# A change to a kernel

A Trainium2 kernel in Tile for eight cores. Each change is traced through the code before it is run; then its result is given, and at the end why.

## The inputs

From the reference program:

~~~python
kernel_name = 'mk_flamingo_gated_d1_seqx_r4_c52141'
~~~

The reference program's inputs, by name, type and shape, before any split over the cores:

~~~text
x: bfloat16 [8, 256, 512]
ctx_512: bfloat16 [8, 256, 128]
g_xattn: bfloat16 [1]
g_ffn: bfloat16 [1]
L0_ffn_gate_w: bfloat16 [1408, 512]
L0_ffn_up_w: bfloat16 [1408, 512]
L0_ffn_down_w: bfloat16 [512, 1408]
L0_ffn_gate_s: bfloat16 [1408]
L0_ffn_up_s: bfloat16 [1408]
L0_ffn_down_s: bfloat16 [512]
~~~

## The kernel

This version passes the check below.

~~~python
import concourse.bass as bass
from concourse import mybir
from concourse.libnrt import (
    PhysicalAddress,
    get_dma_mask_from_physical,
    logical_to_physical_core_id,
)
F32 = mybir.dt.float32
BF16 = mybir.dt.bfloat16
ALU = mybir.AluOpType
AF = mybir.ActivationFunctionType
ENG = mybir.EngineType
BRANCH = (ENG.PE, ENG.Activation, ENG.DVE, ENG.Pool, ENG.SP)
N_CORES = 8
GROUPS = [list(range(N_CORES))]
EPS = 1e-5
NT = 11
K_NORM2 = 170.0
def input_shard_spec():
    cores = ("core_a", "core_b", "hbm")
    return {
        "x": (cores, None, None),
        "ctx_512": (cores, None, None),
    }
def kernel(tc, ins, outs):
    nc = tc.nc
    x, ctx = ins["x"], ins["ctx_512"]
    gw, uw, dw = ins["L0_ffn_gate_w"], ins["L0_ffn_up_w"], ins["L0_ffn_down_w"]
    gs, us, ds = ins["L0_ffn_gate_s"], ins["L0_ffn_up_s"], ins["L0_ffn_down_s"]
    out = outs[0]
    with (
        tc.tile_pool(name="one", bufs=1) as one,
        tc.tile_pool(name="work", bufs=2) as work,
        tc.tile_pool(name="small", bufs=4) as small,
        tc.tile_pool(name="pp", bufs=3) as pp,
        tc.tile_pool(name="psc", bufs=2, space=bass.MemoryType.PSUM) as psc,
        tc.tile_pool(name="pgu", bufs=2, space=bass.MemoryType.PSUM) as pgu,
        tc.tile_pool(name="pm", bufs=2, space=bass.MemoryType.PSUM) as pm,
    ):
        x_sb = one.tile([128, 2, 512], BF16, name="x_sb")
        ctx_sb = one.tile([128, 2, 8, 16], BF16, name="ctx_sb")
        s_rows = one.tile([2 * NT, 128], BF16, name="s_rows")
        s_col = one.tile([128, 2 * NT], F32, name="s_col")
        h_col = one.tile([128, NT], F32, name="h_col")
        c_col = one.tile([128, NT], F32, name="c_col")
        ds_row = one.tile([128, 512], BF16, name="ds_row")
        ds_tg = one.tile([128, 512], BF16, name="ds_tg")
        g_t = one.tile([128, 4, NT * 128], BF16, name="g_t")
        u_t = one.tile([128, 4, NT * 128], BF16, name="u_t")
        d_t = one.tile([128, NT, 512], BF16, name="d_t")
        d_s = one.tile([128, NT, 512], BF16, name="d_s")
        g_in = one.tile([128, 2], BF16, name="g_in")
        tg_x = one.tile([128, 1], F32, name="tg_x")
        sq = one.tile([128, 16, 16], F32, name="sq")
        norm2 = one.tile([128, 16], F32, name="norm2")
        too_long = one.tile([128, 16], BF16, name="too_long")
        flag = one.tile([1, 1], mybir.dt.int32, name="flag")
        tg = one.tile([128, 2], F32, name="tg")
        ones = one.tile([128, 128], BF16, name="ones")
        ident = one.tile([128, 128], BF16, name="ident")
        neg_half = one.tile([128, 1], F32, name="neg_half")
        v_aug = one.tile([128, 2, 8, 17], BF16, name="v_aug")
        knat = one.tile([128, 2, 4 * 144], BF16, name="knat")
        km = one.tile([128, 4, 2, 128], BF16, name="km")
        recv = [
            one.tile([128, 8, n], BF16, name=f"recv{i}") for i, n in enumerate((512, 256, 256))
        ]
        class LayerNorm:
            def __init__(self, name, chunks):
                self.name, self.chunks = name, chunks
                self.st = small.tile([128, chunks, 6], F32, name=f"st_{name}", tag="st")
            def stats(self, i, src):
                nc.vector.bn_stats(self.st[:, i], src)
            def aggregate(self):
                self.mv = small.tile([128, 2], F32, name=f"mv_{self.name}", tag="mv")
                self.ve = small.tile([128, 1], F32, name=f"ve_{self.name}", tag="ve")
                nc.vector.bn_aggr(self.mv[:], self.st[:])
                nc.vector.tensor_scalar(self.ve[:], self.mv[:, 1:2], EPS, None, ALU.add)
            def rstd(self):
                self.rs = small.tile([128, 1], F32, name=f"rs_{self.name}", tag="rs")
                nc.gpsimd.tensor_tensor(self.rs[:], self.ve[:], neg_half[:], ALU.pow)
            def apply(self, dst, src):
                nc.vector.tensor_scalar(
                    dst, src, self.mv[:, 0:1], self.rs[:, 0:1], ALU.subtract, ALU.mult
                )
        kps, qt = {}, {}
        def bank(shape, dtype, name):
            whole = pm.tile([128, 512 if dtype == F32 else 1024], dtype, name=name, tag="m")
            n = 1
            for d in shape[1:]:
                n *= d
            flat = whole[0 : shape[0], 0:n]
            if len(shape) == 2:
                return flat
            dims = "abc"[: len(shape) - 1]
            sizes = {d: e for d, e in zip(dims[1:], shape[2:])}
            return flat.rearrange(f"p ({' '.join(dims)}) -> p {' '.join(dims)}", **sizes)
        def keys_transposed(half):
            kps[half] = bank([128, 2, 2, 128], BF16, f"kps{half}")
            for j in range(2):
                for t in range(2):
                    lo = 128 * (2 * half + j)
                    nc.tensor.transpose(kps[half][:, j, t], knat[:, t, lo : lo + 128], ident[:])
        sc_of, p_of, pv_of, x1_of, ln_of = {}, {}, {}, {}, {}
        def unit(i):
            return i // 8, (i % 8) // 2, i % 2
        def scores(i):
            s, j, t = unit(i)
            sc_of[i] = psc.tile([128, 2, 4, 128], F32, name=f"sc{i}", tag="sc")
            for h in range(2):
                rows = slice(64 * h, 64 * (h + 1))
                nc.tensor.matmul(
                    sc_of[i][:, h], lhsT=km[rows, j, t], rhs=qt[s][rows], start=True, stop=True
                )
        def exponent(i):
            p_of[i] = pp.tile([128, 2, 4, 128], BF16, name=f"p{i}", tag="p")
            nc.scalar.activation(p_of[i][:], sc_of[i][:], AF.Exp, scale=0.25)
        def values(i):
            s, j, t = unit(i)
            if t == 0:
                pv_of[s, j] = bank([128, 8, 17], F32, f"pv{s}{j}")
            for h in range(2):
                for g in range(4):
                    nc.tensor.matmul(
                        pv_of[s, j][:, 4 * h + g], lhsT=p_of[i][:, h, g],
                        rhs=v_aug[:, t, j + 4 * h], start=t == 0 and h == 0 and g == 0,
                        stop=t == 1, skip_group_check=True,
                    )
        def pair(t, j):
            return t.rearrange("p (h j e) -> p h j e", h=2, j=4)[:, :, j]
        def finalize(s, j):
            pv = pv_of[s, j]
            if j == 0:
                x1_of[s] = one.tile([128, 512], F32, name=f"x1_{s}")
                ln_of[s] = LayerNorm(f"f{s}", 8)
            rec = small.tile([128, 8, 1], F32, name=f"rec{s}{j}", tag="rec")
            nc.vector.reciprocal(rec[:], pv[:, :, 16:17])
            at = work.tile([128, 8, 16], F32, name=f"at{s}{j}", tag="at")
            nc.vector.tensor_tensor(
                at[:], pv[:, :, 0:16], rec[:].to_broadcast([128, 8, 16]), ALU.mult
            )
            nc.vector.scalar_tensor_tensor(
                pair(x1_of[s][:], j), at[:].rearrange("p (h g) d -> p h (g d)", h=2), tg_x[:],
                pair(x_sb[:, s], j), ALU.mult, ALU.add,
            )
            pair_stats(s, j)
        def pair_stats(s, j):
            for h in range(2):
                ln_of[s].stats(2 * j + h, pair(x1_of[s][:], j)[:, h])
        def subtract_max():
            q_half = one.tile([128, 2, 2, 4, 128], BF16, name="q_half")
            nc.vector.memset(q_half[:], 0.0)
            for s in range(2):
                for h in range(2):
                    rows = slice(64 * h, 64 * (h + 1))
                    nc.vector.tensor_copy(q_half[rows, s, h], qt[s][rows])
            pv = bank([128, 2, 17], F32, "pvx")
            with tc.For_i(0, 4, name="pairs") as j:
                for s, h, g0 in [(s, h, g0) for s in range(2) for h in range(2) for g0 in (0, 2)]:
                    sn = pgu.tile([128, 2, 256], F32, name=f"sn{s}{h}{g0}", tag="gu")
                    for n in range(2):
                        nc.tensor.matmul(
                            sn[:, n], lhsT=q_half[:, s, h, g0 + n],
                            rhs=km[:, bass.ds(j, 1)].rearrange("p c t k -> p (c t k)"),
                            start=True, stop=True,
                        )
                    top = small.tile([128, 2], F32, name=f"top{s}{h}{g0}", tag="top")
                    nc.vector.tensor_reduce(
                        out=top[:], in_=sn[:], axis=mybir.AxisListType.X, op=ALU.max
                    )
                    bias = small.tile([128, 2], F32, name=f"bias{s}{h}{g0}", tag="bias")
                    nc.vector.tensor_scalar(bias[:], top[:], -0.25, None, ALU.mult)
                    pn = work.tile([128, 2, 256], BF16, name=f"pn{s}{h}{g0}", tag="pn")
                    for n in range(2):
                        nc.scalar.activation(
                            pn[:, n], sn[:, n], AF.Exp, bias=bias[:, n : n + 1], scale=0.25
                        )
                    pt_ps = pgu.tile([128, 2, 2, 128], BF16, name=f"pt_ps{s}{h}{g0}", tag="gu")
                    for n in range(2):
                        for t in range(2):
                            nc.tensor.transpose(
                                pt_ps[:, n, t], pn[:, n, 128 * t : 128 * (t + 1)], ident[:]
                            )
                    pt = work.tile([128, 2, 2, 128], BF16, name=f"pt{s}{h}{g0}", tag="pt")
                    nc.vector.tensor_copy(pt[:], pt_ps[:])
                    for n in range(2):
                        for t in range(2):
                            nc.tensor.matmul(
                                pv[:, n], lhsT=pt[:, n, t],
                                rhs=v_aug[:, t, bass.ds(j + 4 * h, 1)].rearrange("p c e -> p (c e)"),
                                start=t == 0, stop=t == 1,
                            )
                    rec = small.tile([128, 2, 1], F32, name=f"recx{s}{h}{g0}", tag="recx")
                    nc.vector.reciprocal(rec[:], pv[:, :, 16:17])
                    at = work.tile([128, 2, 16], F32, name=f"atx{s}{h}{g0}", tag="atx")
                    nc.vector.tensor_tensor(
                        at[:], pv[:, :, 0:16], rec[:].to_broadcast([128, 2, 16]), ALU.mult
                    )
                    cols = x_sb[:, s, bass.ds(64 * j + (256 * h + 16 * g0), 32)]
                    nc.vector.scalar_tensor_tensor(
                        cols, at[:].rearrange("p h d -> p (h d)"), tg[:, 0:1], cols,
                        ALU.mult, ALU.add,
                    )
            for i in (11, 12):
                nc.scalar.activation(
                    sc_of[i][:].rearrange("p h g q -> p (h g q)"),
                    x_sb[:].rearrange("p s e -> p (s e)"), AF.Copy, scale=0.0,
                )
            nc.vector.memset(qt[1][:], 0.0)
            nc.vector.memset(tg_x[:], 0.0)
            nc.vector.memset(pv_of[1, 1], 1.0)
            for s, pairs in ((0, range(4)), (1, range(1))):
                for j in pairs:
                    nc.vector.tensor_copy(pair(x1_of[s][:], j), pair(x_sb[:, s], j))
                    pair_stats(s, j)
        zq = {}
        def queries_apply(s):
            zq[s] = work.tile([128, 4, 8, 16], BF16, name=f"zq{s}", tag="zq")
            src = x_sb[:, s].rearrange("p (c g d) -> p c g d", c=8, g=4)
            dst = zq[s][:].rearrange("p g c d -> p c g d")
            for g in (slice(0, 2), slice(2, 4)) if s == 0 else (slice(0, 4),):
                lns[s].apply(dst[:, :, g], src[:, :, g])
        def queries_transpose(s):
            qt[s] = one.tile([128, 4, 128], BF16, name=f"qt{s}")
            n = 2 if s == 0 else 4
            for g0 in range(0, 4, n):
                ps = pgu.tile([128, n, 128], BF16, name=f"qps{s}{g0}", tag="gu")
                for g in range(n):
                    nc.tensor.transpose(
                        ps[:, g], zq[s][:, g0 + g].rearrange("p c d -> p (c d)"), ident[:]
                    )
                nc.vector.tensor_copy(qt[s][:, g0 : g0 + n], ps[:])
        with tc.manual_schedule():
            nc.sync.dma_start(out=x_sb[:, 0], in_=x[0, 0:128, :])
            nc.scalar.dma_start(
                out=ctx_sb[:], in_=ctx[0].rearrange("(t p) (k d) -> p t k d", p=128, d=16)
            )
            nc.vector.memset(ones[:], 1.0)
            nc.vector.memset(neg_half[:], -0.5)
            nc.sync.dma_start(out=x_sb[:, 1], in_=x[0, 128:256, :])
            warm = small.tile([128, 1], F32, name="warm", tag="warm")
            nc.scalar.activation(warm[:], neg_half[:], AF.Exp)
            for i in range(3):
                lo, hi = 512 * i, min(512 * (i + 1), NT * 128)
                k0, k1 = 4 * i, min(4 * (i + 1), NT)
                nc.sync.dma_start_transpose(
                    out=d_t[:, k0:k1], in_=dw[:, 128 * k0 : 128 * k1]
                )
                for src, dst in ((gw, g_t), (uw, u_t)):
                    nc.sync.dma_start_transpose(out=dst[:, :, lo:hi], in_=src[lo:hi, :])
            nc.gpsimd.affine_select(
                out=ident[:], in_=ones[:], pattern=[[-1, 128]], compare_op=ALU.is_equal,
                fill=0.0, base=0, channel_multiplier=1,
            )
            for i, name in enumerate(("g_xattn", "g_ffn")):
                nc.gpsimd.dma_start(
                    out=g_in[:, i : i + 1],
                    in_=ins[name][:].unsqueeze(0).to_broadcast([128, 1]),
                )
            nc.gpsimd.dma_start(out=ds_row[:], in_=ds[:].unsqueeze(0).to_broadcast([128, 512]))
            for w, src in enumerate((gs, us)):
                nc.gpsimd.dma_start(
                    out=s_rows[NT * w : NT * (w + 1), :],
                    in_=src.rearrange("(k p) -> k p", p=128),
                )
            nc.vector.memset(knat[:], 0.0)
            nc.vector.memset(v_aug[:, :, :, 16:17], 1.0)
            heat = psc.tile([128, 4, 128], F32, name="heat", tag="sc")
            for i in range(6):
                nc.tensor.matmul(
                    heat[:], lhsT=ones[:], rhs=ones[:].unsqueeze(1).to_broadcast([128, 4, 128]),
                    start=True, stop=True,
                )
            lns = [LayerNorm(f"q{s}", 1) for s in range(2)]
            lns[0].stats(0, x_sb[:, 0])
            for h in range(2):
                nc.vector.tensor_copy(
                    knat[:].rearrange("p t (j e) -> p t j e", e=144)[:, :, :, 64 * h : 64 * h + 16],
                    ctx_sb[:, :, 4 * h : 4 * h + 4],
                )
            lns[0].aggregate()
            lns[0].rstd()
            nc.gpsimd.tensor_copy(v_aug[:, :, :, 0:16], ctx_sb[:])
            for half in range(2):
                keys_transposed(half)
                nc.scalar.copy(km[:, 2 * half : 2 * half + 2], kps[half])
            queries_apply(0)
            queries_transpose(0)
            scores(0)
            exponent(0)
            scores(1)
            nc.scalar.activation(tg[:], g_in[:], AF.Tanh)
            nc.gpsimd.tensor_copy(tg_x[:], tg[:, 0:1])
            nc.gpsimd.tensor_tensor(
                sq[:], ctx_sb[:].rearrange("p t k d -> p (t k) d"),
                ctx_sb[:].rearrange("p t k d -> p (t k) d"), ALU.mult,
            )
            lns[1].stats(0, x_sb[:, 1])
            lns[1].aggregate()
            lns[1].rstd()
            queries_apply(1)
            nc.gpsimd.tensor_scalar(ds_tg[:], ds_row[:], tg[:, 1:2], None, ALU.mult)
            def scale_down(k0, k1):
                for k in range(k0, k1):
                    nc.gpsimd.tensor_tensor(d_s[:, k], d_t[:, k], ds_tg[:], ALU.mult)
            scale_down(0, 5)
            for i in range(8):
                if i:
                    exponent(i)
                scores(i + 2)
                values(i)
                if i % 2:
                    finalize(*unit(i)[:2])
                if i == 2:
                    queries_transpose(1)
                if i == 3:
                    s_ps = pgu.tile([128, 2 * NT], BF16, name="s_ps", tag="gu")
                    nc.tensor.transpose(s_ps[:], s_rows[:], ident[0 : 2 * NT, 0 : 2 * NT])
                    nc.vector.tensor_copy(s_col[:], s_ps[:])
                    nc.vector.tensor_scalar(h_col[:], s_col[:, 0:NT], 0.5, None, ALU.mult)
                    nc.vector.tensor_tensor(c_col[:], h_col[:], s_col[:, NT:], ALU.mult)
                if i == 4:
                    nc.vector.tensor_reduce(
                        out=norm2[:], in_=sq[:], axis=mybir.AxisListType.X, op=ALU.add
                    )
                    nc.vector.tensor_scalar(too_long[:], norm2[:], K_NORM2, None, ALU.is_gt)
                if i == 6:
                    fl_ps = pgu.tile([1, 16], F32, name="fl_ps", tag="gu")
                    nc.tensor.matmul(
                        fl_ps[:], lhsT=ones[:, 0:1], rhs=too_long[:], start=True, stop=True
                    )
                    nc.vector.tensor_reduce(
                        out=flag[:], in_=fl_ps[:], axis=mybir.AxisListType.X, op=ALU.max
                    )
            def gate_up(w, k, b):
                return (g_t, u_t)[w][:, b, 128 * k : 128 * (k + 1)]
            groups = [(s, k, min(k + 2, NT)) for s in range(2) for k in range(0, NT, 2)]
            gu_of, zt_of, zf_of = {}, {}, {}
            hdn = [one.tile([128, NT, 128], BF16, name=f"hdn{s}") for s in range(2)]
            pieces = []
            halves = [slice(256 * n, 256 * (n + 1)) for n in range(2)]
            def normalize(s):
                zf_of[s] = work.tile([128, 512], BF16, name=f"zf{s}", tag="z")
                for cols in halves:
                    ln_of[s].apply(zf_of[s][:, cols], x1_of[s][:, cols])
            def transpose_z(s):
                if s not in zt_of:
                    zt_of[s] = one.tile([128, 4, 128], BF16, name=f"zt{s}")
                for n in range(2):
                    if s == 0:
                        ps = pgu.tile([128, 2, 128], BF16, name=f"zps{s}{n}", tag="gu")
                    else:
                        ps = bank([128, 2, 128], BF16, f"zps{s}{n}")
                    for b in range(2):
                        lo = 128 * (2 * n + b)
                        nc.tensor.transpose(ps[:, b], zf_of[s][:, lo : lo + 128], ident[:])
                    nc.vector.tensor_copy(zt_of[s][:, 2 * n : 2 * n + 2], ps[:])
            def multiply(n, only=None, redo=False):
                s, k0, k1 = groups[n]
                pool, tag = ((pgu, "gu"), (psc, "sc"))[n in (5, 6, 9, 10)]
                if only in (None, 0) and not redo:
                    gu_of[n] = pool.tile([128, 2, 2, 128], F32, name=f"gu{n}", tag=tag)
                for k in range(k0, k1) if only is None else (k0 + only,):
                    for w in range(2):
                        for b in range(4):
                            nc.tensor.matmul(
                                gu_of[n][:, w, k - k0], lhsT=gate_up(w, k, b),
                                rhs=zt_of[s][:, b], start=b == 0, stop=b == 3,
                            )
            def gate(n):
                s, k0, k1 = groups[n]
                th = small.tile([128, 2, 128], F32, name=f"th{n}", tag="th")
                for k in range(k0, k1):
                    nc.scalar.activation(
                        th[:, k - k0], gu_of[n][:, 0, k - k0], AF.Tanh, scale=h_col[:, k : k + 1]
                    )
                w = k1 - k0
                nc.vector.scalar_tensor_tensor(
                    th[:, 0:w], th[:, 0:w], 1.0, gu_of[n][:, 0, 0:w], ALU.add, ALU.mult
                )
                for k in range(k0, k1):
                    nc.vector.scalar_tensor_tensor(
                        hdn[s][:, k], th[:, k - k0], c_col[:, k : k + 1],
                        gu_of[n][:, 1, k - k0], ALU.mult, ALU.mult,
                    )
            def project(s, lo, hi):
                yo = bank([128, hi - lo], F32, f"yo{s}{lo}")
                for k in range(NT):
                    nc.tensor.matmul(
                        yo, lhsT=hdn[s][:, k], rhs=d_s[:, k, lo:hi],
                        start=k == 0, stop=k == NT - 1,
                    )
                o = one.tile([128, hi - lo], BF16, name=f"o{s}{lo}")
                nc.vector.tensor_tensor(o[:], yo, x1_of[s][:, lo:hi], ALU.add)
                pieces.append((s, lo, hi, o))
            ln_of[0].aggregate()
            ln_of[0].rstd()
            scale_down(5, 10)
            normalize(0)
            for i in range(8, 16):
                exponent(i)
                if i >= 13:
                    gate(i - 13)
                if i >= 11:
                    multiply(i - 11)
                if i + 2 < 16:
                    scores(i + 2)
                if i == 9:
                    unsafe = nc.values_load(flag[:], engines=BRANCH, min_val=0, max_val=128)
                values(i)
                if i == 10:
                    transpose_z(0)
                    with tc.If(unsafe > 0, name="long_keys"):
                        subtract_max()
                        ln_of[0].aggregate()
                        ln_of[0].rstd()
                        normalize(0)
                        transpose_z(0)
                if i % 2:
                    finalize(*unit(i)[:2])
            ln_of[1].aggregate()
            ln_of[1].rstd()
            scale_down(10, NT)
            gate(3)
            multiply(5)
            normalize(1)
            gate(4)
            transpose_z(1)
            gate(5)
            multiply(6)
            project(0, 0, 512)
            for n in range(6, 12):
                if n + 1 < 12:
                    multiply(n + 1)
                gate(n)
            project(1, 0, 256)
            project(1, 256, 512)
            with tc.collective(
                replica_groups=GROUPS, shared_outs=[r[:] for r in recv], sems=6
            ) as cc:
                for arm in tc.SwitchCoreId([ENG.Pool, ENG.SP, ENG.Activation], n=256):
                    r = arm.logical % N_CORES
                    base = arm.logical - r
                    par = arm.node_id_4
                    me = arm.pa.phys
                    def phys(q):
                        return logical_to_physical_core_id(base + q, par, trn_type="TRN2")
                    ph0 = phys(0)
                    pa0 = PhysicalAddress.from_phys(ph0, node_id=par)
                    groups = ((1, 4), (4, 8))
                    if r == 0:
                        cc.wait_entry_barrier(synchronizes=[t[:] for t in recv])
                    for i, (s, lo, hi, o) in enumerate(pieces):
                        if r:
                            cc.remote_dma(
                                recv[i][:, r], o[:], remote_sem=cc.sems[2 * i + (r >= 4)],
                                pid=pa0.pnc, routing_id=pa0.rid,
                                dma_engine_mask=get_dma_mask_from_physical(me, ph0),
                            )
                            continue
                        dst = out[:, 128 * s : 128 * (s + 1), lo:hi].rearrange("r p e -> p r e")
                        nc.sync.dma_start(out=dst[:, 0], in_=o[:])
                        for j, (r0, r1) in enumerate(groups):
                            total = sum(
                                get_dma_mask_from_physical(phys(q), ph0).bit_count()
                                for q in range(r0, r1)
                            )
                            cc.wait_inc(cc.sems[2 * i + j], total, acquire=[recv[i][:, r0:r1]])
                            queue = nc.scalar if i and j else nc.sync
                            queue.dma_start(out=dst[:, r0:r1], in_=recv[i][:, r0:r1])
~~~

## The check

Each version is built for the chip and then run in the instruction-level simulator with its race detector on. The run must end, and the outputs must be finite and agree with the reference within bounds. A version can fail by a data race, a semaphore race, a deadlock, NaN or inf, wrong values, a read of memory that it has not written, or a refusal by the build. The simulator fills memory that was never written with NaN and refuses most reads of bytes that still belong to an earlier tile. Tile gives a tile its slot at its first write; tiles of one tag take their slots in the order in which the code first writes them, while other ready work may be reordered; a deadlock over slots is found when the kernel is built.

## Change 1, to the kernel above

~~~diff
--- before.py
+++ after.py
@@ -154,7 +154,7 @@
                 for h in range(2):
                     rows = slice(64 * h, 64 * (h + 1))
                     nc.vector.tensor_copy(q_half[rows, s, h], qt[s][rows])
-            pv = bank([128, 2, 17], F32, "pvx")
+            pv = pv_of[1, 0][:, 0:2]
             with tc.For_i(0, 4, name="pairs") as j:
                 for s, h, g0 in [(s, h, g0) for s in range(2) for h in range(2) for g0 in (0, 2)]:
                     sn = pgu.tile([128, 2, 256], F32, name=f"sn{s}{h}{g0}", tag="gu")
@@ -208,11 +208,11 @@
                 )
             nc.vector.memset(qt[1][:], 0.0)
             nc.vector.memset(tg_x[:], 0.0)
+            nc.vector.memset(pv_of[1, 0], 1.0)
             nc.vector.memset(pv_of[1, 1], 1.0)
-            for s, pairs in ((0, range(4)), (1, range(1))):
-                for j in pairs:
-                    nc.vector.tensor_copy(pair(x1_of[s][:], j), pair(x_sb[:, s], j))
-                    pair_stats(s, j)
+            for j in range(4):
+                nc.vector.tensor_copy(pair(x1_of[0][:], j), pair(x_sb[:, 0], j))
+                pair_stats(0, j)
         zq = {}
         def queries_apply(s):
             zq[s] = work.tile([128, 4, 8, 16], BF16, name=f"zq{s}", tag="zq")
@@ -304,6 +304,10 @@
                 for k in range(k0, k1):
                     nc.gpsimd.tensor_tensor(d_s[:, k], d_t[:, k], ds_tg[:], ALU.mult)
             scale_down(0, 5)
+            nc.vector.tensor_reduce(
+                out=norm2[:], in_=sq[:], axis=mybir.AxisListType.X, op=ALU.add
+            )
+            nc.vector.tensor_scalar(too_long[:], norm2[:], K_NORM2, None, ALU.is_gt)
             for i in range(8):
                 if i:
                     exponent(i)
@@ -319,12 +323,7 @@
                     nc.vector.tensor_copy(s_col[:], s_ps[:])
                     nc.vector.tensor_scalar(h_col[:], s_col[:, 0:NT], 0.5, None, ALU.mult)
                     nc.vector.tensor_tensor(c_col[:], h_col[:], s_col[:, NT:], ALU.mult)
-                if i == 4:
-                    nc.vector.tensor_reduce(
-                        out=norm2[:], in_=sq[:], axis=mybir.AxisListType.X, op=ALU.add
-                    )
-                    nc.vector.tensor_scalar(too_long[:], norm2[:], K_NORM2, None, ALU.is_gt)
-                if i == 6:
+                if i == 3:
                     fl_ps = pgu.tile([1, 16], F32, name="fl_ps", tag="gu")
                     nc.tensor.matmul(
                         fl_ps[:], lhsT=ones[:, 0:1], rhs=too_long[:], start=True, stop=True
@@ -357,7 +356,7 @@
                     nc.vector.tensor_copy(zt_of[s][:, 2 * n : 2 * n + 2], ps[:])
             def multiply(n, only=None, redo=False):
                 s, k0, k1 = groups[n]
-                pool, tag = ((pgu, "gu"), (psc, "sc"))[n in (5, 6, 9, 10)]
+                pool, tag = ((pgu, "gu"), (psc, "sc"))[n in (3, 4, 7, 8, 11)]
                 if only in (None, 0) and not redo:
                     gu_of[n] = pool.tile([128, 2, 2, 128], F32, name=f"gu{n}", tag=tag)
                 for k in range(k0, k1) if only is None else (k0 + only,):
@@ -369,6 +368,19 @@
                             )
             def gate(n):
                 s, k0, k1 = groups[n]
+                if s:
+                    si = small.tile([128, 2, 128], F32, name=f"si{n}", tag="th")
+                    for k in range(k0, k1):
+                        nc.scalar.activation(
+                            si[:, k - k0], gu_of[n][:, 0, k - k0], AF.Silu,
+                            scale=s_col[:, k : k + 1],
+                        )
+                    for k in range(k0, k1):
+                        nc.vector.scalar_tensor_tensor(
+                            hdn[s][:, k], si[:, k - k0], s_col[:, NT + k : NT + k + 1],
+                            gu_of[n][:, 1, k - k0], ALU.mult, ALU.mult,
+                        )
+                    return
                 th = small.tile([128, 2, 128], F32, name=f"th{n}", tag="th")
                 for k in range(k0, k1):
                     nc.scalar.activation(
@@ -399,10 +411,8 @@
             normalize(0)
             for i in range(8, 16):
                 exponent(i)
-                if i >= 13:
-                    gate(i - 13)
-                if i >= 11:
-                    multiply(i - 11)
+                if i in (13, 15):
+                    gate((i - 13) // 2)
                 if i + 2 < 16:
                     scores(i + 2)
                 if i == 9:
@@ -416,16 +426,23 @@
                         ln_of[0].rstd()
                         normalize(0)
                         transpose_z(0)
-                if i % 2:
-                    finalize(*unit(i)[:2])
+                    finalize(1, 0)
+                if i >= 11:
+                    multiply((i - 11) // 2, (i - 11) % 2)
+                    if i % 2:
+                        finalize(*unit(i)[:2])
+            multiply(2, 1)
             ln_of[1].aggregate()
             ln_of[1].rstd()
             scale_down(10, NT)
+            multiply(3)
+            gate(2)
+            multiply(4)
+            normalize(1)
             gate(3)
             multiply(5)
-            normalize(1)
+            transpose_z(1)
             gate(4)
-            transpose_z(1)
             gate(5)
             multiply(6)
             project(0, 0, 512)
~~~

### Trace

1. Hunks in order.
 - `subtract_max` takes `pv_of[1, 0][:, 0:2]` (pool `pm`, tag "m") as scratch, where it took a new bank.
 - It adds `memset(pv_of[1, 0], 1.0)` and drops the s=1, j=0 copy and stats.
 - `norm2` and `too_long` move ahead of the first unit loop.
 - `fl_ps` and `flag` move from i=6 to i=3 (`pgu`).
 - The `psc` set in `multiply` becomes 3, 4, 7, 8, 11.
 - `gate` gets a Silu branch for s=1 (`s_col`, tag "th").
 - The second loop runs `gate` at 13 and 15, moves `finalize(1, 0)` to i=10, and splits `multiply` into single k.
 - The tail reorders gates 2 to 5 and multiplies 3 to 5.

2. PSUM budget. `psc` holds 2 × 4 KiB = 4 banks, `pgu` 2 banks and `pm` 2 banks, 8 in all. The largest tile of each tag is unchanged. A `gu` tile of 2×2×128 fp32 is 2 KiB, which is one bank, and it fits a 4 KiB "sc" slot.

3. Is `pv_of[1, 0]` alive and complete at i=10? `values(8)` creates it, `values(9)` ends it, and `values(10)` creates pv11 before the `If`. Tag "m" runs kps0, kps1, pv00, pv01, pv02, pv03, pv10, pv11. pv10 follows pv02 in its slot, released by `finalize(0, 2)` at i=5. pv11 follows pv03, released at i=7. Both slots are then held, and the branch asks for no third one. pv12 at i=12 needs pv10's slot, whose last reader is `finalize(1, 0)` at i=10. pv13 at i=14 needs pv11's, released at i=11. No wait points forward in program order.

4. Does the scratch use compute properly? The slice is [128, 2, 17] fp32, and `pv[:, n]` takes 17 columns. For each n, t=0 has start and t=1 has stop. The start for n=1 clears bits of the whole bank but not the data of n=0, as the Trainium skill's PSUM page says, and n=0 is finished by then. The DVE reads `pv[:, :, 16:17]` and `pv[:, :, 0:16]` before the next group's matmul, and Tile tracks that dependency. The old contents of pv10 are needed nowhere in the taken branch.

5. Is finalization right after the taken branch? All eight blocks of pv10 are 1.0, so `rec` is 1 and `at` is 1. `tg_x` is 0, so `x1` for (1, 0) becomes `x_sb[:, 1]` pair 0, which the loop has already updated. An overflow in pv10 has been overwritten, so 0 × inf cannot arise. `pair_stats(1, 0)` runs once, inside `finalize`. For (1, 1), `values(11)` adds finite data to 1.0: sc11 is zeroed by the Copy with scale 0, so p11 is 1. With j=0, `x1_of[1]` and `ln_of[1]` are created after the `If`, and the branch no longer names them. The indentation places `finalize(1, 0)` outside the `with tc.If`, so it runs on both paths.

6. Untaken path: `finalize(1, 0)` reads pv10, which nobody has changed since `values(9)`. The remaining calls are i=11 → (1,1), 13 → (1,2) and 15 → (1,3). Every pair has its stats before `ln_of[1].aggregate()`.

7. Can the moved `norm2` read `sq` too early or block? Pool writes `sq` before `lns[1].rstd()`. DVE reaches the reduce after `queries_apply(1)`, which itself needs that later Pool result. The producer is therefore not behind any DVE instruction that follows. `ctx_sb` is the source and is loaded.

8. `fl_ps` at i=3: tag "gu" runs qps00, qps02, qps10 (i=2), s_ps, fl_ps. fl_ps takes the slot of qps10, whose DVE copy is issued at i=2. `too_long` is written before the loop. `flag` is ready well before `values_load` at i=9. The matmul output [1, 16] from a [128, 1] lhsT is as before.

9. Split multiplies: i=11 is (0,0), i=12 (0,1), i=13 (1,0), i=14 (1,1), i=15 (2,0), then `multiply(2, 1)`. Columns k are 0, 1, 2, 3, 4, 5. Each `only=0` creates the tile. Does a start in the second half spoil the first? It clears only bits, and both w groups of the first k have stopped, so the data stays. `zt_of[0]` exists from i=10.

10. Gates against multiplies: `gate(0)` at 13 follows (0,1) at 12, and `gate(1)` at 15 follows (1,1) at 14. `gate(2)` follows `multiply(2, 1)` and `multiply(3)`. Gates 3, 4 and 5 each follow their multiply.

11. Slots for gu. On "gu", gu2 at i=15 needs gu0, released by `gate(0)` at 13. gu5 needs gu1, released by `gate(1)`. gu6 needs gu2, released by `gate(2)`. gu9 needs gu5 and gu10 needs gu6; both gates come earlier. On "sc", gu3 takes the slot of sc14 and gu4 that of sc15, both read by exponents already issued. gu7 needs gu3, gu8 needs gu4 and gu11 needs gu7; `gate(7)` at n=7 precedes `multiply(11)` at n=10. No slot waits on a later gate.

12. Tail as a cycle test. PE runs multiply 2, 3, 4, 5, then the transposes of z1. DVE runs aggregate, gate 2, normalize 1, gate 3, z copies, gate 4. The transposes wait on `normalize(1)`, which sits behind gate 2, which needs only multiply 2. The z copies wait on the transposes, which sit behind multiply 5, which needs only `gate(1)`. `zps1` tiles use "m" slots of pv12 and pv13, both finalized. `project(0)` follows `gate(5)` and `scale_down(10, NT)`.

13. Silu arithmetic. The old form is (tanh(0.5·gs·g)+1)·g·(0.5·gs·us)·u, which equals silu(gs·g)·us·u. The new one is `AF.Silu` with scale `s_col[:, k]`, times `s_col[:, NT + k]` = us, times u. These agree. The index `NT + k` reaches 21 in a 22-wide tile. `si` is SBUF and gu is the only PSUM tensor input of the DVE instruction. Group 11 has one k, so only `si[:, 0]` is written and read. The Trainium skill's ScalarE page lists Silu among the functions; it does not give its table set or error bound. The compiler places the table load.

14. "th" has four slots of 1 KiB with the same shape, and each is released by its own gate's DVE instructions. `hdn[1]` is filled for all 11 k through groups 6 to 11.

15. Weighing: no failing line was found. The riskiest new access is the reuse of pv10 as scratch before it is finalized. It closes by `memset(pv_of[1, 0], 1.0)` together with `memset(tg_x[:], 0.0)`, followed by `finalize(1, 0)` after the `If`. What remains is Silu's treatment by the simulator and its accuracy, which the printed lines do not show. The forecast is a pass.

Verdict before the run: it passes the check (chance of passing: 82 in 100).

### Result

The version passed the check.

## Why change 1 passed

A near version deadlocked:

~~~text
concourse.bass_interp.DeadlockException: Deadlock detected!
Tile pvx_478 (needed by I-479, BassTileLoopBlock from kernel.py::158) is waiting for a slot of tag 'm' of pool 'pm' (bufs=2); all of that tag's slots are held by pv10_412, pv11_453.
If the tiles on a line above must be live at the same time, raise bufs= for their tag or give some of them another tag.
Core 0, ins I-699, InstActivation from kernel.py::205 deadlocked waiting for instruction I-646, InstTensorScalarPtr from kernel.py::200 to complete in instruction I-699
Core 0, ins I-699, InstActivation from kernel.py::205 deadlocked waiting for instruction I-672, InstTensorScalarPtr from kernel.py::200 to complete in instruction I-699
[cut]
~~~

From that version to this one:

~~~diff
--- before.py
+++ after.py
@@ -155,5 +155,5 @@
                     rows = slice(64 * h, 64 * (h + 1))
                     nc.vector.tensor_copy(q_half[rows, s, h], qt[s][rows])
-            pv = bank([128, 2, 17], F32, "pvx")
+            pv = pv_of[1, 0][:, 0:2]
             with tc.For_i(0, 4, name="pairs") as j:
                 for s, h, g0 in [(s, h, g0) for s in range(2) for h in range(2) for g0 in (0, 2)]:
~~~

The change creates `pv11` in `values(10)` and only afterwards calls `finalize(1, 0)`, the last reader of `pv10`. Pool `pm` has `bufs=2` for tag "m", so inside the `If` both slots are held. The near version asked there for a third tile with `pv = bank([128, 2, 17], F32, "pvx")`. The message names exactly this: `pvx_478` waits for tag 'm', held by `pv10_412, pv11_453`. Its slot would come free only in code after the `If`. The instructions listed further down, I-699 waiting for I-646 and I-672, are likely consequences, since both sides are in the branch behind the missing tile.

The line that prevents it is `pv = pv_of[1, 0][:, 0:2]`: no new slot is wanted. In the passing kernel before the change `bank(...)` was safe, because `finalize(1, 0)` ran at i=9 and had released `pv10`.

Borrowing an unread tile stays correct because the taken branch then runs `memset(pv_of[1, 0], 1.0)` and `memset(tg_x[:], 0.0)`. The later `finalize(1, 0)` therefore adds 0 × 1 to `x_sb` and gives that pair, with its stats, once. The untaken path leaves `pv10` alone.

The rule that decides is the slot rule, stated by the check and confirmed by the message. Behaviour on a chip: not run.

The trace in hindsight. The forecast was right. Step 3 decided it: both "m" slots are held at the `If` and "the branch asks for no third one", which is what the near run shows from the other side. Step 5 covered the cost of the borrowing, the overwritten `pv10`, and closed it with the two memsets. Steps 8, 9, 11 and 12 recount correctly: `fl_ps` takes the slot of `qps10`, columns k run 0 to 5, gu5 needs gu1, gu11 needs gu7. Step 15 left open how the simulator treats `AF.Silu` and its accuracy; the pass settles that for the simulator's check only. Which path of the `If` the check's inputs took is not printed, so the pass alone does not prove step 5.

To carry over. When a tile's last reader is moved past a conditional block, count the slots of its tag that are held at the block's entry against the tiles the block creates; if the block borrows the unread tile instead, check what the later reader gets on each path.
